# A change to a kernel

A Trainium2 kernel in raw Bass. Each change is traced through the code before it is run; then its result is given, and at the end why.

## The inputs

From the reference program:

~~~python
kernel_name = 'mk_adj_seq_d2_adj_256_977db7'
~~~

The reference program's inputs, by name, type and shape:

~~~text
x: float32 [64, 256, 256]
adj: int32 [64, 256, 256]
L0_gnn_Wq: float32 [256, 256]
L0_gnn_bq: float32 [256]
L0_gnn_Wk: float32 [256, 256]
L0_gnn_bk: float32 [256]
L0_gnn_Wv: float32 [4, 256, 256]
L0_gnn_bv: float32 [4, 256]
L0_gnn_Wo: float32 [256, 256]
L0_gnn_bo: float32 [256]
L0_gnn_W1: float32 [256, 1024]
L0_gnn_b1: float32 [1024]
L0_gnn_W2: float32 [1024, 256]
L0_gnn_b2: float32 [256]
L0_gnn_g1: float32 [256]
L0_gnn_beta1: float32 [256]
L0_gnn_g2: float32 [256]
L0_gnn_beta2: float32 [256]
L1_gnn_Wq: float32 [256, 256]
L1_gnn_Wk: float32 [256, 256]
L1_gnn_Wv: float32 [256, 256]
L1_gnn_Wffn: float32 [256, 512]
L1_gnn_g1: float32 [256]
L1_gnn_b1: float32 [256]
L1_gnn_g2: float32 [256]
L1_gnn_b2: float32 [256]
~~~

## The kernel

This version passes the check below. Parts that the changes do not touch are left out, as marked.

~~~python
from contextlib import ExitStack, nullcontext
import concourse.bass as bass
from concourse import mybir
ALU = mybir.AluOpType
ACT = mybir.ActivationFunctionType
F32 = mybir.dt.float32
F16 = mybir.dt.float16
BF16 = mybir.dt.bfloat16
I32 = mybir.dt.int32
AX_X = mybir.AxisListType.X
P = 128
B = 64
N = 256
D = 256
H = 8
DH = D // H
FF = 1024
DC = D // P
NT = N // P
HQ = P // DH
EPS = 1e-5
NEG = -9e15
ALPHA = 0.2
U = 4
RSQRT_MAGIC = float(0x5F3759DF)
NEWTON = 3
def back(b, k):
    return b[0] + (b[1] - k) // U, (b[1] - k) % U
def number(b):
    return b[0] * U + b[1]
def exists(b):
    return not isinstance(b[0], int) or 0 <= number(b) < B
def count(b, per, n):
    return b[0] * (U * per) + (b[1] * per + n)
def uses(b, slots):
    return b[0] * (U // slots) + (b[1] // slots + 1)
def after(b, per, n):
    if isinstance(b[0], int) and number(b) < 0:
        return None
    return count(b, per, n)
def rows(dram, b):
    if isinstance(b[0], int):
        return dram[number(b)]
    part = dram[bass.ds(number(b), 1)]
    return part.rearrange("o p a n -> (o p) a n")
def run_steps(eng, step, tail):
    for n in range(2 * U):
        step((n // U, n % U))
    with eng.Fori(2, B // U) as q:
        for r in range(U):
            step((q, r))
    for r in range(tail):
        step((B // U + r // U, r % U))
def newton_scratch(ctx, nc, name, n):
    return {k: ctx.enter_context(nc.sbuf_tensor(f"{name}_{k}", [P, n], I32 if k == "bits" else F32))
            for k in ("var", "half", "bits", "root", "prod", "neg_mean")}
def attention_layer(nc, layer, x_in, x_out, adj, w, scr, consts, other_edges=None, general=False):
    first = layer == 0
    L = f"l{layer}{'g' if general else ''}_"
# ... lines 60 to 68 left out
    NATW = D * len(terms)
    NHALF = NATW // 512 if first else 1
    plan = ([] if first else [("xT", 0)]) + [("q", 0), ("k", 0)]
    plan += [("n", (t, c)) for t in range(NT) for c in range(NHALF)] if first else [("n", (0, 0))]
    NU = len(plan)
    PIECES = NT * NHALF if first else 1
    XB = 2 if first else U
    PTB = 4
    MB = 2 if general else 4
    NPARTS = NU - PIECES if first else NU
    if first:
        AT = {"load": 0, "xh": 2, "xl": 2, "edges": 8, "q": 5, "q_hi": 6, "q_lo": 7, "k": 6, "k_hi": 7, "k_lo": 8,
# ... lines 81 to 84 left out
    else:
        AT = {"load": 0, "xT": 3, "xT_hi": 4, "xT_lo": 5, "q": 6, "q_hi": 7, "q_lo": 8, "k": 7, "k_hi": 8, "k_lo": 9,
# ... lines 87 to 89 left out
    MAX_LAG, EXP_LAG, TURN_LAG, LOW_LAG, VALUE_LAG = (0, 1, 2, 3, 4) if first else (1, 2, 3, 4, 5)
    use_name = [what if what != "n" else f"n{arg[0] * NHALF + arg[1]}" for what, arg in plan]
    STEPS_TAIL = AT["store"] // H
    def due(t, h, stage_name):
        at = AT[stage_name]
        b = back(t, at // H)
        return b if at % H == h and exists(b) else None
    def head_due(t, h, lag):
        k = (h - AT["S"] - lag) % H
        return back(t, (AT["S"] + lag + k - h) // H), k
    sems = []
    with ExitStack() as ctx:
        def sb(name, shape, dt):
            return ctx.enter_context(nc.sbuf_tensor(L + name, shape, dt))
        def psum(name, shape, dt=F32):
            return ctx.enter_context(nc.psum_tensor(L + name, shape, dt))
        def sem(name):
            sems.append(nc.alloc_semaphore(L + name))
            return sems[-1]
# ... lines 109 to 112 left out
        wo = sb("wo", [P, 2, DC, D], F16)
        wf = None if first else sb("wf", [P, 2, DC, D], F16)
        ident = sb("ident", [P, P], F32)
# ... lines 116 to 129 left out
        mask = sb("mask", [P, 2, masks, NT * N], F16) if first else sb("mask", [P, 2, NT * N], BF16)
        leaky4 = None if first else sb("leaky4", [P, 2, NT, N], F32)
        neg_e = None if first else sb("neg_e", [P, 2, NT, N], F32)
        neg_max = sb("neg_max", [P, 2, NT], F32)
        prob = sb("prob", [P, 2, NT, N], F32)
# ... lines 135 to 137 left out
        rinv = sb("rinv", [P, NT, H], F32)
        hs = sb("hs", [P, 2, NT, D], F32)
        hh = sb("hh", [P, DC, N], F16)
        hl = sb("hl", [P, DC, N], F16)
        res = sb("res", [P, 2, NT, D], F32)
        resb = sb("resb", [P, 2, NT, D], F32)
# ... lines 144 to 148 left out
        stats = [sb(f"stats{i}", [P, NT, 6], F32) for i in range(2)]
# ... lines 150 to 152 left out
        score = [psum(f"score{i}", [P, NT, N]) for i in range(2)]
# ... lines 154 to 156 left out
        back_bank = psum("back_bank", [P, 512])
# ... lines 158 to 177 left out
        mask_ready = sem("mask_ready")
# ... lines 179 to 183 left out
        scores_done = sem("scores_done")
        relu_done = sem("relu_done")
        max_done = sem("max_done")
        exp_done = sem("exp_done")
# ... lines 188 to 190 left out
        masked = sem("masked")
# ... lines 192 to 197 left out
        hl_ready = sem("hl_ready")
        out_done = sem("out_done")
        res_ready = sem("res_ready")
        y_ready = sem("y_ready")
# ... lines 202 to 207 left out
        affine = sem("affine")
# ... lines 209 to 215 left out
        NORMS = 1 if first else 2
        LAST = NORMS - 1
        PREP = (3 if general else 5) if first else 1
        SEEDS = 4
        ROOTS = 4 * NEWTON + 1
        AFF = 2 if first else 3
        def head_before(b, h, k):
            return (b, h - k) if h >= k else (back(b, 1), h - k + H)
        def head_count(b, h, k=0):
            bb, hh_ = head_before(b, h, k)
            return after(bb, H, hh_ + 1)
        def slot(h):
            return h % 2
        def bank_before(j):
            if j >= 2:
                return 0, j - 2
            return 1, max(k for k in range(NU) if k % 2 == j % 2)
# ... lines 233 to 236 left out
        def where_needed(eng):
            if not general:
                return nullcontext()
            return eng.If(eng.value_load(other_edges[0:1, 0:1], min_val=0, max_val=1 << 20) > 0)
# ... lines 241 to 251 left out
                def held(value):
                    return value if value is None or isinstance(value, int) else sp.to_reg(value)
# ... lines 254 to 354 left out
                    def high_half(h):
                        bt, ht = head_due(t, h, TURN_LAG)
                        if exists(bt):
                            s = slot(ht)
                            act.wait_ge(turned, head_count(bt, ht))
                            if (n := head_count(bt, ht, PTB)) is not None:
                                act.wait_ge(values_done, n)
                            nc.scalar.activation(pt[:, ht % PTB, 0], tprob[s][:], ACT.Copy).then_inc(pt_high, 1)
                    def high_parts(bp, k):
                        tile, c = plan[2 + k][1]
                        act.wait_ge(nat_ready, count(bp, PIECES, k + 1))
                        if k == 0 and (n := after(back(bp, 2), H, H)) is not None:
                            act.wait_ge(values_done, n)
                        nc.scalar.activation(vh[:, bp[1] % 2, tile, c * 512:(c + 1) * 512], nat[:, k],
                                             ACT.Copy).then_inc(vh_ready, 1)
                    def nat_copy(bp, k):
                        act.wait_ge(proj_done, count(bp, NU, 3 + k))
                        if (n := after(back(bp, 1), PIECES, k + 1)) is not None:
                            act.wait_ge(vl_ready, n)
                        nc.scalar.activation(nat[:, k], proj[k % 2][:], ACT.Copy).then_inc(nat_copied, 1)
# ... lines 375 to 424 left out
                def norm_apply(b, k, src, dst, ready, used):
                    act.wait_ge(root_chain[k], count(b, ROOTS, ROOTS))
                    if used is affine:
                        if (n := after(back(b, 2), AFF, 2)) is not None:
                            act.wait_ge(affine, n)
                    elif (n := after(back(b, 1), 1, 1)) is not None:
                        act.wait_ge(used, n)
                    for i in range(NT):
                        last = nc.scalar.activation(dst[:, i], src[:, i], ACT.Identity, scale=nw[k]["root"][:, i:i + 1],
                                                    bias=shift[k][:, i:i + 1])
                    last.then_inc(ready, 1)
# ... lines 436 to 543 left out
                def norm_stats(b, k, src, ready, n):
                    dve.wait_ge(ready, n)
                    for i in range(NT):
                        last = nc.vector.bn_stats(stats[k][:, i], src[:, i])
                    last.then_inc(stats_ready[k], 1)
# ... lines 549 to 679 left out
        def _(pe):
            with where_needed(pe):
                pe.wait_ge(prep, PREP)
                def three(out, lhs_h, lhs_l, rhs_h, rhs_l, start, stop):
                    nc.tensor.matmul(out, lhs_h, rhs_h, start=start, stop=False)
                    nc.tensor.matmul(out, lhs_h, rhs_l, start=False, stop=False)
                    return nc.tensor.matmul(out, lhs_l, rhs_h, start=False, stop=stop)
                def step(t):
# ... lines 688 to 732 left out
                    def turn_back(b, src):
                        for c in range(DC):
                            for tt in range(NT):
                                last = nc.tensor.transpose(back_bank[:, c * N + tt * P:c * N + (tt + 1) * P],
                                                           src[:, tt, c * P:(c + 1) * P], ident[:])
                        last.then_inc(hs_turned, 1)
                    def out_project(b):
                        pe.wait_ge(hl_ready, count(b, 1, 1))
                        for tt in range(NT):
                            for d in range(DC):
                                nodes = slice(tt * P, (tt + 1) * P)
                                last = three(back_bank[:, tt * D:(tt + 1) * D], hh[:, d, nodes], hl[:, d, nodes], wo[:, 0, d], wo[:, 1, d],
                                             d == 0, first and d == DC - 1)
                            for d in range(0 if first else DC):
                                i = b[1] % XB
                                last = three(back_bank[:, tt * D:(tt + 1) * D], xh[:, i, d, nodes], xl[:, i, d, nodes], wf[:, 0, d],
                                             wf[:, 1, d], False, d == DC - 1)
                        last.then_inc(out_done, 1)
                    for h in range(H):
# ... lines 752 to 762 left out
                        if exists(bs):
# ... lines 764 to 771 left out
                            for it in range(NT):
                                last = nc.tensor.matmul(score[s][:, it], stack[:, i, 0, a, c * N + it * P:c * N + (it + 1) * P],
                                                        stack[:, i, 1, a, c * N:(c + 1) * N], start=True, stop=first)
                                if not first:
                                    last = nc.tensor.matmul(score[s][:, it], identb[:], mask[:, i, it * N:(it + 1) * N], start=False, stop=True)
                            last.then_inc(scores_done, 1)
                        for j, name in enumerate(use_name):
                            if bp := due(t, h, name):
# ... lines 780 to 788 left out
                        if exists(bv):
                            s, i = slot(hv), bv[1] % 2
                            pe.wait_ge(masked if first else pt_low, head_count(bv, hv))
                            if hv == 0:
                                if first:
# ... lines 794 to 807 left out
                if watch:
                    pe.wait_ge(back_read, B)
                    pe.wait_ge(odd_found, 1)
                    nc.tensor.matmul(back_bank[:], ones[:], odd[:], start=True, stop=True).then_inc(odd_counted, 1)
    nc.clear_and_free_semaphores(sems)
    nc.all_engine_barrier()
def attention_first(nc, x_in, x_out, adj, w, scr, scr_m, consts, other_edges):
    PAIRS = H // 2
    L = "a_"
    MROWS = 2 * H
    SHIFT = 4096.0
    KQ = 3 * DH
    KS = KQ + 2
    RING = U
    AT = {"load": 0, "xh": 4, "xl": 5, "q": 7, "k": 9, "v0": 11, "v1": 13, "q_hi": 8, "k_hi": 10, "q_lo": 8, "k_lo": 10,
          "v0_out": 12, "v1_out": 14, "adj": 10, "store_qk": 11, "edges": 15, "S": 16, "max": 17, "mask": 22,
          "turn_max": 24, "m_hi": 25, "m_lo": 25, "store_m": 26, "ST": 29, "exp": 30, "masked": 31, "values": 34, "res": 36,
          "evac": 41, "turn_sum": 42, "rinv": 43, "spread": 44, "resb": 43, "norm": 45, "hh": 45, "hl": 46, "out": 46, "y": 47,
          "stats": 48, "z": 50, "affine": 51, "store": 52}
    STEPS_TAIL = AT["store"] // H
    def due(t, h, stage_name):
        at = AT[stage_name]
        b = back(t, at // H)
        return b if at % H == h and exists(b) else None
    def pair_due(t, h, stage_name):
        for k in range(PAIRS):
            at = AT[stage_name] + 2 * k
            b = back(t, at // H)
            if at % H == h and exists(b):
                return b, k
        return None
    def pair_before(b, k, per):
        return after(b, PAIRS, k) if k else after(back(b, 1), PAIRS, PAIRS)
    sems = []
    with ExitStack() as ctx:
        def sb(name, shape, dt):
            return ctx.enter_context(nc.sbuf_tensor(L + name, shape, dt))
        def psum(name, shape, dt=F32):
            return ctx.enter_context(nc.psum_tensor(L + name, shape, dt))
        def sem(name):
            sems.append(nc.alloc_semaphore(L + name))
            return sems[-1]
# ... lines 850 to 854 left out
        wo = sb("wo", [P, 2, DC, D], F16)
        ident = sb("ident", [P, P], F32)
# ... lines 857 to 869 left out
        values = sb("values", [P, RING, NT, 2 * D], F32)
        mask = sb("mask", [P, 2, NT * N], F16)
        neg_max = sb("neg_max", [P, 2, P], F32)
        max_rows = sb("max_rows", [MROWS, 2, 2, P], F16)
        prob = sb("prob", [P, PAIRS, 2, NT * N], F32)
        linked = sb("linked", [P, PAIRS, 2, NT * N], F32)
        sums_sb = sb("sums_sb", [P, N], F32)
        heads_sb = sb("heads_sb", [P, DC, N], F32)
        rinv = sb("rinv", [P, NT, DC, HQ], F32)
        rinv_wide = sb("rinv_wide", [P, NT, DC, HQ * DH], F32)
        heads_n = sb("heads_n", [P, DC, N], F32)
        hh = sb("hh", [P, DC, N], F16)
        hl = sb("hl", [P, DC, N], F16)
        res = sb("res", [P, 2, NT, D], F32)
        resb = sb("resb", [P, 2, NT, D], F32)
# ... lines 885 to 887 left out
        stats = sb("stats", [P, NT, 6], F32)
# ... lines 889 to 896 left out
        score = psum("score", [P, 2, NT, N])
        score_t = psum("score_t", [P, 2, NT, N])
        heads_t = psum("heads_t", [P, DC, N])
        sums_t = psum("sums_t", [P, 512])
        proj = psum("proj", [P, 512])
        back_bank = psum("back_bank", [P, 512])
# ... lines 903 to 921 left out
        mask_ready = sem("mask_ready")
# ... lines 923 to 926 left out
        scores_done = sem("scores_done")
        max_done = sem("max_done")
        max_turned = sem("max_turned")
        max_high = sem("max_high")
        max_low = sem("max_low")
        scores_t_done = sem("scores_t_done")
        exp_done = sem("exp_done")
        link_done = sem("link_done")
# ... lines 935 to 943 left out
        hl_ready = sem("hl_ready")
        out_done = sem("out_done")
        res_ready = sem("res_ready")
        y_ready = sem("y_ready")
# ... lines 948 to 952 left out
        affine = sem("affine")
        PREP = 6
        SEEDS = 4
        ROOTS = 4 * NEWTON + 1
        LOADS = 6 * 16
# ... lines 958 to 965 left out
            def held(value):
                return value if value is None or isinstance(value, int) else sp.to_reg(value)
# ... lines 968 to 1021 left out
        def _(act):
            act.dma_start(ident[:], consts["ident"]).then_inc(consts_in, 16)
            act.dma_start(vrow[:], w["vrow"].unsqueeze(0).to_broadcast([P, 3, D])).then_inc(consts_in, 16)
            act.dma_start(vcol[:], w["vcol"]).then_inc(consts_in, 16)
            act.dma_start(bias_n[:], w["bias_n"][:, 0:2 * D].to_broadcast([P, 2 * D])).then_inc(consts_in, 16)
            for n, (dst, src) in enumerate(wlist):
                act.wait_ge(w_loaded[n], 16)
                if n == 0:
                    act.wait_ge(prep, 1)
                nc.scalar.activation(dst[:, 0], stage[:, n], ACT.Copy).then_inc(split_h, 1)
            act.wait_ge(w_loaded[3], 32)
            act.wait_ge(prep, 2)
            nc.scalar.activation(wn[:, 0], stage_n[:], ACT.Copy).then_inc(split_h, 1)
            act.wait_ge(consts_in, 64)
            act.wait_ge(prep, PREP)
            def step(t):
                for h in range(H):
                    if due_pair := pair_due(t, h, "exp"):
                        be, k = due_pair
                        act.wait_ge(scores_t_done, count(be, PAIRS, k + 1))
                        if k % 2 == 0 and (n := after(back(be, 1), 4, k + 2)) is not None:
                            act.wait_ge(values_done, n)
                        nc.scalar.activation(prob[:, k].rearrange("p e n -> p (e n)"),
                                             score_t[:].rearrange("p e t n -> p (e t n)"), ACT.Exp).then_inc(exp_done, 1)
                    for j, name in enumerate(("q", "k")):
                        if bp := due(t, h, name + "_hi"):
# ... lines 1048 to 1055 left out
                    if bx := due(t, h, "xh"):
                        act.wait_ge(x_loaded[bx[1] % U], uses(bx, U) * 16)
                        if (n := after(back(bx, 2), 4, 4)) is not None:
                            act.wait_ge(proj_done, n)
                        nc.scalar.activation(xh[:, bx[1] % 2], x_sb[:, bx[1] % U], ACT.Copy).then_inc(xh_ready, 1)
                    if bm := due(t, h, "m_hi"):
                        i = bm[1] % 2
                        act.wait_ge(max_turned, count(bm, 1, 1))
                        if exists(back(bm, 2)):
                            act.wait_ge(max_stored[i], uses(back(bm, 2), 2) * 16)
                        nc.scalar.activation(max_rows[:, i, 0], back_bank[0:MROWS, 0:P], ACT.Copy, scale=1.0 / SHIFT).then_inc(max_high, 1)
                    if bv := due(t, h, "evac"):
                        act.wait_ge(values_done, count(bv, 4, 4))
                        if (n := after(back(bv, 1), 1, 1)) is not None:
                            act.wait_ge(sums_turned, n)
                            act.wait_ge(norm_ready, n)
                        nc.scalar.activation(sums_sb[:], sums_t[:, 0:N], ACT.Copy).then_inc(sums_out, 1)
                        nc.scalar.activation(heads_sb[:], heads_t[:], ACT.Copy).then_inc(heads_out, 1)
                    if bv := due(t, h, "rinv"):
                        act.wait_ge(rinv_ready, count(bv, 1, 1))
                        if (n := after(back(bv, 1), 1, 1)) is not None:
                            act.wait_ge(spread_done, n)
                        nc.scalar.activation(rinv_wide[:].rearrange("p t c (a r) -> p (t c a) r", a=HQ),
                                             rinv[:].rearrange("p t c a -> p (t c a)").unsqueeze(2).to_broadcast([P, NT * DC * HQ, DH]),
                                             ACT.Copy).then_inc(rinv_wide_ready, 1)
                    if bf := due(t, h, "hh"):
                        act.wait_ge(norm_ready, count(bf, 1, 1))
                        if (n := after(back(bf, 1), 1, 1)) is not None:
                            act.wait_ge(out_done, n)
                        nc.scalar.activation(hh[:], heads_n[:], ACT.Copy).then_inc(hh_ready, 1)
                    if bg := due(t, h, "z"):
                        i = bg[1] % 2
                        act.wait_ge(root_chain, count(bg, ROOTS, ROOTS))
                        if (n := after(back(bg, 2), 2, 2)) is not None:
                            act.wait_ge(affine, n)
                        for tt in range(NT):
                            last = nc.scalar.activation(z[:, i, tt], y[:, i, tt], ACT.Identity, scale=nw["root"][:, tt:tt + 1],
                                                        bias=shift[:, tt:tt + 1])
                        last.then_inc(z_ready, 1)
                    if ba := due(t, h, "mask"):
                        i = ba[1] % 2
                        act.wait_ge(adj_loaded[i], uses(ba, 2) * 16)
                        if (n := after(back(ba, 2), PAIRS, PAIRS)) is not None:
                            act.wait_ge(link_done, n)
                        nc.scalar.activation(mask[:, i], adj_sb[:, i].rearrange("p t n -> p (t n)"), ACT.Sign).then_inc(mask_ready, 1)
                    if ba := due(t, h, "edges"):
                        i = ba[1] % 2
# ... lines 1103 to 1109 left out
        def _(pool):
            pool.wait_ge(prep, PREP)
            def step(t):
                for h in range(H):
                    if bf := due(t, h, "hl"):
                        pool.wait_ge(hh_ready, count(bf, 1, 1))
                        if (n := after(back(bf, 1), 1, 1)) is not None:
                            pool.wait_ge(out_done, n)
                        nc.gpsimd.tensor_tensor(hl[:], heads_n[:], hh[:], ALU.subtract).then_inc(hl_ready, 1)
                    if bx := due(t, h, "xl"):
                        pool.wait_ge(xh_ready, count(bx, 1, 1))
                        if (n := after(back(bx, 2), 4, 4)) is not None:
                            pool.wait_ge(proj_done, n)
                        nc.gpsimd.tensor_tensor(xl[:, bx[1] % 2], x_sb[:, bx[1] % U], xh[:, bx[1] % 2], ALU.subtract).then_inc(xl_ready, 1)
                    if ba := due(t, h, "edges"):
                        i = ba[1] % 2
                        pool.wait_ge(edges_summed, count(ba, 1, 1))
                        if (n := after(back(ba, 1), 1, 1)) is not None:
                            pool.wait_ge(edges_seen, n)
                        nc.gpsimd.tensor_tensor(edge_total[:, i], edge_total[:, 1 - i], edge_sum[:, i], ALU.add).then_inc(edges_seen, 1)
                    if bf := due(t, h, "resb"):
                        i = bf[1] % 2
                        pool.wait_ge(res_loaded[i], uses(bf, 2) * 16)
                        if (n := after(back(bf, 2), 1, 1)) is not None:
                            pool.wait_ge(y_ready, n)
                        nc.gpsimd.tensor_tensor(resb[:, i], res[:, i], vrow[:, 0:1].to_broadcast([P, NT, D]), ALU.add).then_inc(res_ready, 1)
                    if bg := due(t, h, "stats"):
                        s = nw
                        pool.wait_ge(seed_chain, count(bg, SEEDS, SEEDS))
                        n = 0
                        for _ in range(NEWTON):
                            for out, a, c, op in ((s["prod"], s["half"], s["root"], ALU.mult), (s["prod"], s["prod"], s["root"], ALU.mult),
                                                  (s["prod"], s["prod"], three_halves, ALU.add), (s["root"], s["root"], s["prod"], ALU.mult)):
                                nc.gpsimd.tensor_tensor(out[:], a[:], c[:], op).then_inc(root_chain, 1)
                                n += 1
                                pool.wait_ge(root_chain, count(bg, ROOTS, n))
                        nc.gpsimd.tensor_tensor(shift[:], s["neg_mean"][:], s["root"][:], ALU.mult).then_inc(root_chain, 1)
                    if bz := due(t, h, "affine"):
                        i = bz[1] % 2
                        pool.wait_ge(z_ready, count(bz, 1, 1))
                        nc.gpsimd.tensor_tensor(z[:, i], z[:, i], vrow[:, 1:2].to_broadcast([P, NT, D]), ALU.mult).then_inc(affine, 1)
                        pool.wait_ge(affine, count(bz, 2, 1))
                        if exists(back(bz, 2)):
                            pool.wait_ge(out_stored[i], uses(back(bz, 2), 2) * 16)
                        nc.gpsimd.tensor_tensor(z_out[:, i], z[:, i], vrow[:, 2:3].to_broadcast([P, NT, D]), ALU.add).then_inc(affine, 1)
            run_steps(pool, step, STEPS_TAIL)
        @block.vector
        def _(dve):
            dve.wait_ge(w_loaded[0], 16)
            nc.vector.tensor_scalar(stage[:, 0], stage[:, 0], DH ** -0.5, None, ALU.mult).then_inc(prep, 1)
            dve.wait_ge(w_loaded[3], 32)
            nc.vector.tensor_tensor(stage_n[:, :, D:2 * D], stage_n[:, :, D:2 * D], stage_n[:, :, 0:D], ALU.subtract).then_inc(prep, 1)
            for n, (dst, src) in enumerate(wlist):
                dve.wait_ge(split_h, n + 1)
                nc.vector.tensor_tensor(dst[:, 1], stage[:, n], dst[:, 0], ALU.subtract).then_inc(stage_used, 1)
            dve.wait_ge(split_h, len(wlist) + 1)
            nc.vector.tensor_tensor(wn[:, 1], stage_n[:], wn[:, 0], ALU.subtract).then_inc(stage_used, 1)
            nc.vector.memset(three_halves[:], 1.5)
            nc.vector.memset(ones[:], 1.0)
# ... lines 1169 to 1174 left out
            dve.wait_ge(stage_used, len(wlist) + 1)
            nc.vector.tensor_tensor(bias_n[:, D:2 * D], bias_n[:, D:2 * D], bias_n[:, 0:D], ALU.subtract).then_inc(prep, 1)
            dve.wait_ge(prep, 3)
            for c in range(2):
# ... lines 1179 to 1182 left out
            def step(t):
                for h in range(H):
                    if bv := due(t, h, "rinv"):
                        dve.wait_ge(sums_turned, count(bv, 1, 1))
                        if (n := after(back(bv, 1), 1, 1)) is not None:
                            dve.wait_ge(rinv_wide_ready, n)
                        nc.vector.reciprocal(rinv[:].rearrange("p t c a -> p t a c"),
                                             back_bank[:, 0:N].rearrange("p (t a r) -> p t a r", t=NT, a=HQ)[:, :, :, 0:DC]).then_inc(rinv_ready, 1)
                    if bv := due(t, h, "norm"):
                        dve.wait_ge(spread_done, count(bv, 1, 1))
                        dve.wait_ge(heads_out, count(bv, 1, 1))
                        if (n := after(back(bv, 1), 1, 1)) is not None:
                            dve.wait_ge(hl_ready, n)
                        nc.vector.tensor_tensor(heads_n[:], heads_sb[:], back_bank[:].rearrange("p (c n) -> p c n", c=DC),
                                                ALU.mult).then_inc(norm_ready, 1)
                    if bg := due(t, h, "y"):
                        i = bg[1] % 2
                        dve.wait_ge(out_done, count(bg, 1, 1))
                        dve.wait_ge(res_ready, count(bg, 1, 1))
                        if (n := after(back(bg, 2), 1, 1)) is not None:
                            dve.wait_ge(z_ready, n)
                        nc.vector.tensor_tensor(y[:, i], back_bank[:].rearrange("p (t n) -> p t n", t=NT), resb[:, i], ALU.add).then_inc(y_ready, 1)
                    if due_pair := pair_due(t, h, "max"):
                        bm, k = due_pair
                        i, c, a0 = bm[1] % 2, k // 2, 2 * (k % 2)
                        dve.wait_ge(scores_done, count(bm, PAIRS, k + 1))
                        if k == 0 and (n := after(back(bm, 2), 1, 1)) is not None:
                            dve.wait_ge(max_turned, n)
                        nc.vector.tensor_reduce(neg_max[:, i, 0:MROWS].rearrange("p (a c t) -> p c a t", a=HQ, c=DC)[:, c, a0:a0 + 2],
                                                score[:], AX_X, ALU.max, negate=True).then_inc(max_done, 1)
                    if bm := due(t, h, "m_lo"):
                        i = bm[1] % 2
                        dve.wait_ge(max_high, count(bm, 1, 1))
                        nc.vector.scalar_tensor_tensor(out=max_rows[:, i, 1], in0=back_bank[0:MROWS, 0:P], scalar=1.0 / SHIFT,
                                                       in1=max_rows[:, i, 0], op0=ALU.mult, op1=ALU.subtract).then_inc(max_low, 1)
                    if due_pair := pair_due(t, h, "masked"):
                        be, k = due_pair
                        dve.wait_ge(exp_done, count(be, PAIRS, k + 1))
                        if k == 0:
                            dve.wait_ge(mask_ready, count(be, 1, 1))
                        nc.vector.tensor_tensor(linked[:, k], prob[:, k],
                                                mask[:, be[1] % 2].unsqueeze(1).to_broadcast([P, 2, NT * N]), ALU.mult).then_inc(link_done, 1)
                    if bg := due(t, h, "stats"):
                        s, i = nw, bg[1] % 2
                        dve.wait_ge(y_ready, count(bg, 1, 1))
                        for tt in range(NT):
                            last = nc.vector.bn_stats(stats[:, tt], y[:, i, tt])
# ... lines 1230 to 1270 left out
        def _(pe):
            pe.wait_ge(prep, PREP)
            def three(out, lhs_h, lhs_l, rhs_h, rhs_l, start, stop):
                nc.tensor.matmul(out, lhs_h, rhs_h, start=start, stop=False)
                nc.tensor.matmul(out, lhs_h, rhs_l, start=False, stop=False)
                return nc.tensor.matmul(out, lhs_l, rhs_h, start=False, stop=stop)
            def step(t):
                for h in range(H):
                    if due_pair := pair_due(t, h, "ST"):
                        be, k = due_pair
                        r4, c = be[1] % RING, k // 2
                        if k == 0:
                            pe.wait_ge(max_loaded[r4], uses(be, RING) * 16)
                        if (n := pair_before(be, k, PAIRS)) is not None:
                            pe.wait_ge(exp_done, n)
                        for e in range(2):
                            a = 2 * (k % 2) + e
# ... lines 1288 to 1291 left out
                    if due_pair := pair_due(t, h, "S"):
# ... lines 1293 to 1296 left out
                        if (n := pair_before(bs, k, PAIRS)) is not None:
                            pe.wait_ge(max_done, n)
                        for e in range(2):
                            a = 2 * (k % 2) + e
                            for it in range(NT):
                                last = nc.tensor.matmul(score[:, e, it], stack[0:KQ, r4, 0, a, c * N + it * P:c * N + (it + 1) * P],
                                                        stack[0:KQ, r4, 1, a, c * N:(c + 1) * N], start=True, stop=True)
                        last.then_inc(scores_done, 1)
                    if bm := due(t, h, "turn_max"):
                        pe.wait_ge(max_done, count(bm, PAIRS, PAIRS))
                        if (n := after(back(bm, 3), 1, 1)) is not None:
                            pe.wait_ge(y_ready, n)
                        nc.tensor.transpose(back_bank[:, 0:P], neg_max[:, bm[1] % 2], ident[:]).then_inc(max_turned, 1)
                    if bv := due(t, h, "turn_sum"):
                        pe.wait_ge(sums_out, count(bv, 1, 1))
                        if (n := after(back(bv, 1), 1, 1)) is not None:
                            pe.wait_ge(y_ready, n)
                        if exists(back(bv, -2)):
                            pe.wait_ge(max_low, count(back(bv, -2), 1, 1))
                        for it in range(NT):
                            last = nc.tensor.transpose(back_bank[:, it * P:(it + 1) * P], sums_sb[:, it * P:(it + 1) * P], ident[:])
                        last.then_inc(sums_turned, 1)
                    for j, name in enumerate(("q", "k")):
                        if bp := due(t, h, name):
                            if j == 0:
                                pe.wait_ge(xl_ready, count(bp, 1, 1))
# ... lines 1323 to 1344 left out
                    if due_half := pair_due(t, h, "values"):
                        bv, k = due_half
                        c, jt = k // 2, k % 2
                        r4 = bv[1] % RING
                        pe.wait_ge(link_done, count(bv, PAIRS, 2 * c + 2))
                        if k == 0:
                            pe.wait_ge(v_ready, count(bv, NT, NT))
                            if (n := after(back(bv, 1), 1, 1)) is not None:
                                pe.wait_ge(sums_out, n)
                                pe.wait_ge(heads_out, n)
                        cols = slice(jt * N, (jt + 1) * N)
# ... lines 1356 to 1364 left out
                                                            (linked if term else prob)[:, pair, e, cols],
                                                            start=jt == 0 and term == 0, stop=jt == 1 and term == 1)
                        last.then_inc(values_done, 1)
                    if bv := due(t, h, "spread"):
                        pe.wait_ge(rinv_wide_ready, count(bv, 1, 1))
                        for c in range(DC):
                            for it in range(NT):
                                last = nc.tensor.transpose(back_bank[:, c * N + it * P:c * N + (it + 1) * P],
                                                           rinv_wide[:, it, c], ident[:])
                        last.then_inc(spread_done, 1)
                    if bf := due(t, h, "out"):
                        pe.wait_ge(hl_ready, count(bf, 1, 1))
                        for tt in range(NT):
                            nodes = slice(tt * P, (tt + 1) * P)
                            for d in range(DC):
                                last = three(back_bank[:, tt * D:(tt + 1) * D], hh[:, d, nodes], hl[:, d, nodes], wo[:, 0, d], wo[:, 1, d],
                                             d == 0, d == DC - 1)
                        last.then_inc(out_done, 1)
            run_steps(pe, step, STEPS_TAIL)
            pe.wait_ge(y_ready, B)
            pe.wait_ge(odd_found, 1)
            nc.tensor.matmul(back_bank[:], ones[:], odd[:], start=True, stop=True).then_inc(odd_counted, 1)
    nc.clear_and_free_semaphores(sems)
    nc.all_engine_barrier()
def feed_forward(nc, x_in, x_out, w, consts):
    G = 2
    PAIRS = B // G
    TOK = G * N
    TT = TOK // P
    FC = FF // P
    ROOTS = 4 * NEWTON + 1
    SEEDS = 4
    LOW = 8
    with ExitStack() as ctx:
        def sb(name, shape, dt):
            return ctx.enter_context(nc.sbuf_tensor("f_" + name, shape, dt))
        def psum(name, shape, dt=F32):
            return ctx.enter_context(nc.psum_tensor("f_" + name, shape, dt))
        def sem(name):
            return ctx.enter_context(nc.semaphore("f_" + name))
# ... lines 1405 to 1407 left out
        ident = sb("ident", [P, P], F32)
# ... lines 1409 to 1421 left out
        stats = sb("stats", [P, TT, 6], F32)
# ... lines 1423 to 1434 left out
        down_done, y_ready, stats_ready, mv_ready = (sem(s) for s in ("down_done", "y_ready", "stats_ready", "mv_ready"))
        seed_chain, root_chain, z_ready, affine = (sem(s) for s in ("seed_chain", "root_chain", "z_ready", "affine"))
        def have(b):
            return not isinstance(b[0], int) or 0 <= number(b) < PAIRS
        def pair_rows(dram, b):
            pairs = dram.rearrange("(b g) p t n -> b p g (t n)", g=G)
            if isinstance(b[0], int):
                return pairs[number(b)]
            return pairs[bass.ds(number(b), 1)].rearrange("o p g n -> (o p) g n")
        def run(eng, step):
            for n in range(2 * U):
                step((n // U, n % U))
            with eng.Fori(2, PAIRS // U) as q:
                for r in range(U):
                    step((q, r))
            for r in range(3):
                step((PAIRS // U, r))
        block = ctx.enter_context(nc.Block())
        def stages(t):
            return t, back(t, 1), back(t, 2), back(t, 3)
# ... lines 1455 to 1459 left out
            def step(t):
                bx, bu, bd, bn = stages(t)
                if have(bx):
                    i = bx[1] % 4
                    if (n := after(back(bx, 4), 1, 1)) is not None:
                        sp.wait_ge(xb_ready, n)
                    sp.dma_start(x_sb[:, i].rearrange("p (g t) n -> p g (t n)", g=G), pair_rows(x_in, bx)).then_inc(x_loaded[i], 16)
                if have(bn):
                    i = bn[1] % 2
                    sp.wait_ge(affine, count(bn, 2, 2))
                    sp.dma_start(pair_rows(x_out, bn), z_out[:, i].rearrange("p (g t) n -> p g (t n)", g=G)).then_inc(out_stored[i], 16)
# ... lines 1471 to 1599 left out
            def three(out, lhs_h, lhs_l, rhs_h, rhs_l, start, stop):
                nc.tensor.matmul(out, lhs_h, rhs_h, start=start, stop=False)
                nc.tensor.matmul(out, lhs_h, rhs_l, start=False, stop=False)
                return nc.tensor.matmul(out, lhs_l, rhs_h, start=False, stop=stop)
# ... lines 1604 to 1638 left out
def gnn_kernel(nc, x_t, x_nodes, adj_t, adj, w, out):
    consts = {"ident": w["ident"]}
    mid1 = nc.dram_tensor("after_attention", [B, P, NT, D], F32, kind="Internal").ap()
    mid2 = nc.dram_tensor("after_layer_0", [B, P, NT, D], F32, kind="Internal").ap()
    scr = nc.dram_tensor("qk_scratch", [2, 4, P, DC * N], F16, kind="Internal").ap()
    scr_m = nc.dram_tensor("max_scratch", [2, 2, 2 * H, P], F16, kind="Internal").ap()
    scr1 = nc.dram_tensor("qk_scratch_1", [2, 4, P, DC * N], F16, kind="Internal").ap()
# ... lines 1646 to 1650 left out
    with nc.sbuf_tensor("other_edges", [P, 1], I32) as other_edges:
# ... lines 1652 to 1655 left out
_WEIGHTS = ["L0_gnn_Wq", "L0_gnn_Wk", "L0_gnn_Wv", "L0_gnn_Wo", "L0_gnn_W1", "L0_gnn_W2", "L1_gnn_Wq", "L1_gnn_Wk", "L1_gnn_Wv"]
def kernel(**inputs):
# ... lines 1658 to 1660 left out
    def node_major(a):
        return np.ascontiguousarray(a.reshape(B, NT, P, -1).transpose(0, 2, 1, 3))
    def columns(*vectors):
        return np.ascontiguousarray(np.stack([v.reshape(-1, P).T for v in vectors], axis=1))
# ... lines 1665 to 1680 left out
    w = {k: nc.dram_tensor(k, v.shape, mybir.dt.from_np(v.dtype), kind="ExternalInput").ap() for k, v in arrays.items()}
    out = nc.dram_tensor("out", [B, P, NT, D], F32, kind="ExternalOutput").ap()
# ... lines 1683 to 1687 left out
~~~

## The check

Each version is built for the chip and then run in the instruction-level simulator with its race detector on. The run must end, and the outputs must be finite and agree with the reference within bounds. A version can fail by a data race, a semaphore race, a deadlock, NaN or inf, wrong values, a read of memory that it has not written, or a refusal by the build. The simulator fills memory that was never written with NaN and refuses most reads of bytes that still belong to an earlier tile. The race detector takes semaphore waits and drains, with what follows from them, as order. Queue order serves between TensorE's matmuls and transposes, except in the row-tile case below; on another engine it does not order a compute instruction's write after an earlier compute instruction's read, whatever the distance. It also counts as data races, when nothing orders them, two engines on one PSUM bank and 32-partition quadrant, reads included; two matmuls from different row tiles of one tiling mode into one bank and quadrant; and two Pool instructions in which different Q7 cores both read or both write the same 16 partitions, the cores being counted from each operand's start partition. A wait on an engine's compute instruction covers its earlier compute instructions. Most reads of SBUF or PSUM bytes last written under another tensor's name are refused, padding included.

## Change 1, to the kernel above

~~~diff
--- before.py
+++ after.py
@@ -822,8 +822,8 @@
     AT = {"load": 0, "xh": 4, "xl": 5, "q": 7, "k": 9, "v0": 11, "v1": 13, "q_hi": 8, "k_hi": 10, "q_lo": 8, "k_lo": 10,
           "v0_out": 12, "v1_out": 14, "adj": 10, "store_qk": 11, "edges": 15, "S": 16, "max": 17, "mask": 22,
           "turn_max": 24, "m_hi": 25, "m_lo": 25, "store_m": 26, "ST": 29, "exp": 30, "masked": 31, "values": 34, "res": 36,
-          "evac": 41, "turn_sum": 42, "rinv": 43, "spread": 44, "resb": 43, "norm": 45, "hh": 45, "hl": 46, "out": 46, "y": 47,
-          "stats": 48, "z": 50, "affine": 51, "store": 52}
+          "evac": 41, "turn_sum": 42, "rinv": 43, "spread": 44, "resb": 45, "norm": 46, "hh": 46, "hl": 47, "out": 48, "y": 49,
+          "stats": 50, "z": 52, "affine": 53, "store": 54}
     STEPS_TAIL = AT["store"] // H
     def due(t, h, stage_name):
         at = AT[stage_name]
@@ -870,6 +870,7 @@
         values = sb("values", [P, RING, NT, 2 * D], F32)
         mask = sb("mask", [P, 2, NT * N], F16)
         neg_max = sb("neg_max", [P, 2, P], F32)
+        max_32 = sb("max_32", [MROWS, P], F32)
         max_rows = sb("max_rows", [MROWS, 2, 2, P], F16)
         prob = sb("prob", [P, PAIRS, 2, NT * N], F32)
         linked = sb("linked", [P, PAIRS, 2, NT * N], F32)
@@ -927,6 +928,7 @@
         scores_done = sem("scores_done")
         max_done = sem("max_done")
         max_turned = sem("max_turned")
+        max_out = sem("max_out")
         max_high = sem("max_high")
         max_low = sem("max_low")
         scores_t_done = sem("scores_t_done")
@@ -1063,7 +1065,11 @@
                         act.wait_ge(max_turned, count(bm, 1, 1))
                         if exists(back(bm, 2)):
                             act.wait_ge(max_stored[i], uses(back(bm, 2), 2) * 16)
-                        nc.scalar.activation(max_rows[:, i, 0], back_bank[0:MROWS, 0:P], ACT.Copy, scale=1.0 / SHIFT).then_inc(max_high, 1)
+                        if (n := after(back(bm, 1), 1, 1)) is not None:
+                            act.wait_ge(max_low, n)
+                        nc.scalar.activation(max_32[:], sums_t[0:MROWS, N:N + P], ACT.Copy, scale=1.0 / SHIFT).then_inc(max_out, 1)
+                        act.wait_ge(max_out, count(bm, 1, 1))
+                        nc.scalar.activation(max_rows[:, i, 0], max_32[:], ACT.Copy).then_inc(max_high, 1)
                     if bv := due(t, h, "evac"):
                         act.wait_ge(values_done, count(bv, 4, 4))
                         if (n := after(back(bv, 1), 1, 1)) is not None:
@@ -1116,6 +1122,10 @@
                         if (n := after(back(bf, 1), 1, 1)) is not None:
                             pool.wait_ge(out_done, n)
                         nc.gpsimd.tensor_tensor(hl[:], heads_n[:], hh[:], ALU.subtract).then_inc(hl_ready, 1)
+                    if bm := due(t, h, "m_lo"):
+                        i = bm[1] % 2
+                        pool.wait_ge(max_high, count(bm, 1, 1))
+                        nc.gpsimd.tensor_tensor(max_rows[:, i, 1], max_32[:], max_rows[:, i, 0], ALU.subtract).then_inc(max_low, 1)
                     if bx := due(t, h, "xl"):
                         pool.wait_ge(xh_ready, count(bx, 1, 1))
                         if (n := after(back(bx, 2), 4, 4)) is not None:
@@ -1188,6 +1198,21 @@
                             dve.wait_ge(rinv_wide_ready, n)
                         nc.vector.reciprocal(rinv[:].rearrange("p t c a -> p t a c"),
                                              back_bank[:, 0:N].rearrange("p (t a r) -> p t a r", t=NT, a=HQ)[:, :, :, 0:DC]).then_inc(rinv_ready, 1)
+                    if due_pair := pair_due(t, h, "max"):
+                        bm, k = due_pair
+                        i, c, a0 = bm[1] % 2, k // 2, 2 * (k % 2)
+                        dve.wait_ge(scores_done, count(bm, PAIRS, k + 1))
+                        if k == 0 and (n := after(back(bm, 2), 1, 1)) is not None:
+                            dve.wait_ge(max_turned, n)
+                        nc.vector.tensor_reduce(neg_max[:, i, 0:MROWS].rearrange("p (a c t) -> p c a t", a=HQ, c=DC)[:, c, a0:a0 + 2],
+                                                score[:], AX_X, ALU.max, negate=True).then_inc(max_done, 1)
+                    if due_pair := pair_due(t, h, "masked"):
+                        be, k = due_pair
+                        dve.wait_ge(exp_done, count(be, PAIRS, k + 1))
+                        if k == 0:
+                            dve.wait_ge(mask_ready, count(be, 1, 1))
+                        nc.vector.tensor_tensor(linked[:, k], prob[:, k],
+                                                mask[:, be[1] % 2].unsqueeze(1).to_broadcast([P, 2, NT * N]), ALU.mult).then_inc(link_done, 1)
                     if bv := due(t, h, "norm"):
                         dve.wait_ge(spread_done, count(bv, 1, 1))
                         dve.wait_ge(heads_out, count(bv, 1, 1))
@@ -1202,26 +1227,6 @@
                         if (n := after(back(bg, 2), 1, 1)) is not None:
                             dve.wait_ge(z_ready, n)
                         nc.vector.tensor_tensor(y[:, i], back_bank[:].rearrange("p (t n) -> p t n", t=NT), resb[:, i], ALU.add).then_inc(y_ready, 1)
-                    if due_pair := pair_due(t, h, "max"):
-                        bm, k = due_pair
-                        i, c, a0 = bm[1] % 2, k // 2, 2 * (k % 2)
-                        dve.wait_ge(scores_done, count(bm, PAIRS, k + 1))
-                        if k == 0 and (n := after(back(bm, 2), 1, 1)) is not None:
-                            dve.wait_ge(max_turned, n)
-                        nc.vector.tensor_reduce(neg_max[:, i, 0:MROWS].rearrange("p (a c t) -> p c a t", a=HQ, c=DC)[:, c, a0:a0 + 2],
-                                                score[:], AX_X, ALU.max, negate=True).then_inc(max_done, 1)
-                    if bm := due(t, h, "m_lo"):
-                        i = bm[1] % 2
-                        dve.wait_ge(max_high, count(bm, 1, 1))
-                        nc.vector.scalar_tensor_tensor(out=max_rows[:, i, 1], in0=back_bank[0:MROWS, 0:P], scalar=1.0 / SHIFT,
-                                                       in1=max_rows[:, i, 0], op0=ALU.mult, op1=ALU.subtract).then_inc(max_low, 1)
-                    if due_pair := pair_due(t, h, "masked"):
-                        be, k = due_pair
-                        dve.wait_ge(exp_done, count(be, PAIRS, k + 1))
-                        if k == 0:
-                            dve.wait_ge(mask_ready, count(be, 1, 1))
-                        nc.vector.tensor_tensor(linked[:, k], prob[:, k],
-                                                mask[:, be[1] % 2].unsqueeze(1).to_broadcast([P, 2, NT * N]), ALU.mult).then_inc(link_done, 1)
                     if bg := due(t, h, "stats"):
                         s, i = nw, bg[1] % 2
                         dve.wait_ge(y_ready, count(bg, 1, 1))
@@ -1302,20 +1307,21 @@
                                 last = nc.tensor.matmul(score[:, e, it], stack[0:KQ, r4, 0, a, c * N + it * P:c * N + (it + 1) * P],
                                                         stack[0:KQ, r4, 1, a, c * N:(c + 1) * N], start=True, stop=True)
                         last.then_inc(scores_done, 1)
-                    if bm := due(t, h, "turn_max"):
-                        pe.wait_ge(max_done, count(bm, PAIRS, PAIRS))
-                        if (n := after(back(bm, 3), 1, 1)) is not None:
-                            pe.wait_ge(y_ready, n)
-                        nc.tensor.transpose(back_bank[:, 0:P], neg_max[:, bm[1] % 2], ident[:]).then_inc(max_turned, 1)
                     if bv := due(t, h, "turn_sum"):
                         pe.wait_ge(sums_out, count(bv, 1, 1))
                         if (n := after(back(bv, 1), 1, 1)) is not None:
                             pe.wait_ge(y_ready, n)
-                        if exists(back(bv, -2)):
-                            pe.wait_ge(max_low, count(back(bv, -2), 1, 1))
                         for it in range(NT):
                             last = nc.tensor.transpose(back_bank[:, it * P:(it + 1) * P], sums_sb[:, it * P:(it + 1) * P], ident[:])
                         last.then_inc(sums_turned, 1)
+                    if bf := due(t, h, "out"):
+                        pe.wait_ge(hl_ready, count(bf, 1, 1))
+                        for tt in range(NT):
+                            nodes = slice(tt * P, (tt + 1) * P)
+                            for d in range(DC):
+                                last = three(back_bank[:, tt * D:(tt + 1) * D], hh[:, d, nodes], hl[:, d, nodes], wo[:, 0, d], wo[:, 1, d],
+                                             d == 0, d == DC - 1)
+                        last.then_inc(out_done, 1)
                     for j, name in enumerate(("q", "k")):
                         if bp := due(t, h, name):
                             if j == 0:
@@ -1365,6 +1371,11 @@
                                                             (linked if term else prob)[:, pair, e, cols],
                                                             start=jt == 0 and term == 0, stop=jt == 1 and term == 1)
                         last.then_inc(values_done, 1)
+                    if bm := due(t, h, "turn_max"):
+                        pe.wait_ge(max_done, count(bm, PAIRS, PAIRS))
+                        if (n := after(back(bm, 1), 1, 1)) is not None:
+                            pe.wait_ge(max_out, n)
+                        nc.tensor.transpose(sums_t[:, N:N + P], neg_max[:, bm[1] % 2], ident[:]).then_inc(max_turned, 1)
                     if bv := due(t, h, "spread"):
                         pe.wait_ge(rinv_wide_ready, count(bv, 1, 1))
                         for c in range(DC):
@@ -1372,14 +1383,6 @@
                                 last = nc.tensor.transpose(back_bank[:, c * N + it * P:c * N + (it + 1) * P],
                                                            rinv_wide[:, it, c], ident[:])
                         last.then_inc(spread_done, 1)
-                    if bf := due(t, h, "out"):
-                        pe.wait_ge(hl_ready, count(bf, 1, 1))
-                        for tt in range(NT):
-                            nodes = slice(tt * P, (tt + 1) * P)
-                            for d in range(DC):
-                                last = three(back_bank[:, tt * D:(tt + 1) * D], hh[:, d, nodes], hl[:, d, nodes], wo[:, 0, d], wo[:, 1, d],
-                                             d == 0, d == DC - 1)
-                        last.then_inc(out_done, 1)
             run_steps(pe, step, STEPS_TAIL)
             pe.wait_ge(y_ready, B)
             pe.wait_ge(odd_found, 1)
~~~

### Trace

1. The diff, in order.
- `AT`: resb 43 to 45, norm 45 to 46, hh 46, hl 47, out 48, y 49, stats 50, z 52, affine 53, store 54.
- New SBUF `max_32` [16, 128] F32 and new semaphore `max_out`.
- ACT `m_hi`: reads `sums_t[0:16, N:N+P]`, writes `max_32`, then `max_rows[:, i, 0]`; adds waits on `max_low` and `max_out`.
- `m_lo` moves from DVE to Pool and reads `max_32`.
- DVE: `max` and `masked` move ahead of `norm` and `y`.
- PE: `turn_max` moves behind `values` and writes `sums_t[:, N:N+P]`, waiting on `max_out` of b-1. Its `y_ready` wait is gone, as is the `max_low` wait of `turn_sum`. `out` moves ahead of the projections.

2. New operands. `max_32` takes 512 bytes per partition. ACT may read PSUM as F32. The Pool subtract has only SBUF operands, so the Pool ban on PSUM is kept. ACT writes `max_32` before Pool reads it, through `max_high`. `sums_t` has 512 F32 columns, so 256:384 is inside its one 2 KiB bank. The transpose covers the 16 rows read. Legality closes.

3. `max_32` reuse. Does ACT overwrite it while Pool reads? `m_hi` of b waits `max_low` count b, which is Pool's read for b-1. Within a batch, `act.wait_ge(max_out, count(bm, 1, 1))` orders the second activation after the first. `max_rows[:, i, 1]` is written after `max_high`, behind `max_stored[i]`. That closes.

4. `back_bank`. At step t: turn_sum (42) is h=2 of t-5, rinv h=3, spread h=4, norm h=6; out (48) is h=0 of t-6 and y is h=1. Turn_sum waits `y_ready` of b-1. Spread waits `rinv_wide_ready`, which follows the reciprocal. Out waits `hl_ready`, which follows hh and so norm. Y waits `out_done`. Turn_max no longer uses this bank, so the removed waits are not needed for it.

5. Moved epilogue. 54 // 8 = 6 and 52 // 8 = 6, so the tail length is unchanged. Hh at h=6 follows norm at h=6; hl at h=7 follows hh; out at h=0 of the next step follows hl. Resb at h=5 comes before y, and z at h=4 follows stats at h=2. Only a forward chain appears among the printed waits. The seed and load code is left out.

6. Does the transpose damage the sum accumulation in `sums_t`? `values` trips are 34, 36, 38, 40: h=2, 4, 6, and h=0 of the next step. Turn_max is 24, h=0, and stands behind `values` in the step. At t=5, k=3 of batch 0 is issued first, then the transpose for batch 2. TensorE writes land in issue order, so the group is finished. Other columns keep their data when bits are cleared. The values are safe.

7. Bank `sums_t`, middle trip t=10. PE h=0: k=3 of batch 5, then turn_max of batch 7. ACT h=1: m_hi of 7 waits `max_turned` 8, then evac of 5 reads columns 0:256. Evac stands behind m_hi, so PE cannot be writing the bank during either read. PE h=2: values k=0 of batch 6 waits `sums_out` 6, the evac of batch 5. That evac is later than m_hi of 7 on ACT, and a wait covers earlier instructions. The middle trip is ordered. On the last trips with values but no m_hi there is no transpose either.

8. First trips. The first values k=0 is batch 0 at t=4, h=2. The step before it holds PE turn_max of batch 1 (t=4, h=0) and ACT m_hi of batch 1 (t=4, h=1), which reads `sums_t` partitions 0:16. What holds values k=0 behind that read? `after(back(bv, 1), 1, 1)` with number -1 returns None, so `sums_out` and `heads_out` are skipped.

9. The remaining waits there. `link_done` for batch 0 is 2: masked k=1 at stage 33, t=4, h=1. That waits `exp_done` 2, which is exp k=1 at stage 32, ACT t=4, h=0. This is before m_hi of batch 1 on ACT, so it does not cover it. `v_ready` concerns v copies of batch 0 at stages 12 and 14, far earlier.

10. Other PE waits between turn_max of 1 and this values block. ST k=2 (33, h=1) waits `exp_done` 2, again h=0. S k=1 of batch 2 (18, h=2) waits `max_done` for k=0 of batch 2, DVE h=1. That DVE instruction waits `scores_done` and `max_turned` of batch 0, nothing from m_hi of batch 1. Projection k of batch 3 (h=1) has left-out waits; the q halves that precede it are stage 8, h=0, also before m_hi. Turn_sum, spread and out do not exist yet for any batch. Pool's `max_low` is waited on only by the next m_hi, and `max_loaded` of batch 1 on PE only by ST at t=4, h=5. No printed chain leads from m_hi of 1 to values k=0 of batch 0.

11. Does values k=0 write `sums_t`? The sum matmul lies in left-out lines (step). Printed evidence: evac reads `sums_t[:, 0:N]` after only `values_done` 4, and `values` guards k=0 with `sums_out`. No other printed stage produces sums, and every jt half must contribute. The transposed layout `(t a r)` gives each a its own 32 partitions, a=0 being quadrant 0, where m_hi reads partitions 0:15. Different columns do not help: the Trainium skill's PSUM page counts two engines on one bank and quadrant as a collision whatever the columns, reads included.

12. Weighing. Steady state is guarded by evac standing behind m_hi on ACT. The first batch has no earlier evac, so PE's first sums write and ACT's read of batch 1's maxima in the same bank and quadrant have nothing between them. A detector that works on semaphore order should report it irrespective of timing. No deadlock, value or build fault was found among the printed lines. The doubt is the unseen sums matmul and projection waits. The forecast is a data race as a PSUM bank conflict.

Verdict before the run: it fails with a data race (chance of passing: 24 in 100).

### Result

The version failed with a data race.

~~~text
PsumBankConflict: PSUM bank conflict (core 0): PE WRITE(a_sums_t) and the earlier Activation READ(a_sums_t) both use PSUM bank 5, partitions 0-31, and nothing orders them: the earlier instruction is Activation instruction #36 and engine PE is only synchronized with Activation instructions through #35.
Prior Instruction I-552 : ACT Activation wait:S[a_max_low]>=1 out=[dt.float32@a_max_32_set:[[128, 16], [1, 128]]] in=[dt.float32@a_sums_t_set+256:[[512, 16], [1, 128]], 0, 0.000244140625, 0] func=ActivationFunctionType.Copy  update:S[a_max_out]++1
Current Instruction I-2982 :  PE Matmult out=[dt.float32@a_sums_t_set:[[512, 32], [1, 256]]] in=[dt.float32@a_prob_set:[[4096, 128], [1, 256]], dt.float32@a_pick_set:[[64, 128], [1, 32]]] start_tensor_calc=True stop_tensor_calc=False tile_size=(128, 32) tile_position=(0, 0) 
~~~

## Trying a fix

Step 10 of the trace found it. The Activation READ, instruction #36, is `m_hi` of batch 1, shown by `a_max_low` >= 1; the PE WRITE is the first sums matmul of batch 0. PE is synchronized only through #35. Where `sums_out` is skipped, a wait on `max_out` of batch 1 is missing.

~~~diff
--- before.py
+++ after.py
@@ -1359,4 +1359,6 @@
                                 pe.wait_ge(sums_out, n)
                                 pe.wait_ge(heads_out, n)
+                            else:
+                                pe.wait_ge(max_out, count(back(bv, -1), 1, 1))
                         cols = slice(jt * N, (jt + 1) * N)
                         for term in range(3):
~~~

For batch 0 the wait is `max_out` >= 2, the read of batch 1 at t=4, h=1; its transpose is already issued on PE at h=0, so no cycle appears. Later batches keep `sums_out`, whose evac stands behind the matching `m_hi`. The third `max_out` increment follows ACT's own wait for the second, so the semaphore count is ordered. A fault in left-out lines, hidden so far, remains the main risk. Chance of passing: 84 in 100.

The patched version passed the check.

The run confirms that the one wait in the `else` branch orders the reported pair and that no other fault shows in the check; the patched version was not run on a chip. The wait cures the fault and adds no order for later batches. It gives up the overlap of batch 0's first `values` block with ACT's read of batch 1's maxima.

## Why change 1 failed

The rule that decides the case is that two engines on one PSUM bank and 32-partition quadrant need an order, even at different columns and with a read on one side. It is the check's, and the Trainium skill's PSUM page states it too. Before the change the turned maxima went through `back_bank`, so this ACT read did not touch the bank of the sums.

A run on a chip could go wrong: if the two accesses overlap in time, that page gives `PSUM_COLLISION` and mostly wrong read data.

The trace in hindsight. Steps 8, 9 and 11 decided it, and the pair they name is the one reported.

Step 10's "`max_low` is waited on only by the next m_hi" goes beyond the print, because the store of `max_rows` is left out. Steps 10 and 11 also rested on unseen projection waits and an unseen sums matmul. The message settles both, and the patched version passes with that one wait added.

To carry over. When a transient is moved into spare columns of another PSUM bank, check every use of that bank and quadrant. Walk the first batch apart, where a guard on the previous batch yields None and the order that the steady state gets by way of it is missing.
